# A change to a kernel

A Trainium2 kernel in Tile for eight cores. Each change is traced through the code before it is run; then its result is given, and at the end why.

## The inputs

From the reference program:

~~~python
kernel_name = 'mk_flamingo_gated_d1_seqx_r4_ce8df3'
~~~

The reference program's inputs, by name, type and shape, before any split over the cores:

~~~text
x: bfloat16 [4, 512, 512]
ctx_1024: bfloat16 [4, 512, 256]
g_xattn: bfloat16 [1]
g_ffn: bfloat16 [1]
L0_xattn_in_proj_w: bfloat16 [512, 256]
L0_xattn_conv_w: bfloat16 [512, 4]
L0_xattn_conv_b: bfloat16 [512]
L0_xattn_x_proj_w: bfloat16 [48, 512]
L0_xattn_dt_proj_w: bfloat16 [512, 16]
L0_xattn_dt_proj_b: bfloat16 [512]
L0_xattn_A_log: bfloat16 [512, 16]
L0_xattn_D: bfloat16 [512]
L0_ffn_gate_w: bfloat16 [16, 512]
L0_ffn_w13: bfloat16 [16, 704, 512]
L0_ffn_w2: bfloat16 [16, 512, 352]
L0_ffn_sw13: bfloat16 [1408, 512]
L0_ffn_sw2: bfloat16 [512, 704]
~~~

## The kernel

This version passes the check below.

~~~python
from concourse import mybir
import concourse.bass as bass
from concourse.masks import make_identity
from concourse.replica_groups import get_cc_xor_peer_info
F32 = mybir.dt.float32
BF = mybir.dt.bfloat16
I32 = mybir.dt.int32
ALU = mybir.AluOpType
AF = mybir.ActivationFunctionType
ET = mybir.EngineType
B2 = ("core_a", "core_b")
L = 128
NU = 4
CL = 256
NCH = 2
G = 4
BY_DMA = (8, 0, 1, 2, 3, 4, 5, 6)
BY_PE = (7,)
ORDER = BY_DMA + BY_PE
def input_shard_spec():
    return {
        "x": (B2, None, None),
        "ctx_1024": (B2, None, None),
        "L0_xattn_dt_proj_w": ("hbm", None),
        "L0_xattn_dt_proj_b": ("hbm",),
        "L0_xattn_A_log": ("hbm", None),
        "L0_xattn_D": ("hbm",),
        "L0_ffn_w13": ("hbm", None, None),
        "L0_ffn_w2": ("hbm", None, None),
        "L0_ffn_sw2": (None, "hbm"),
    }
def kernel(tc, ins, outs):
    nc = tc.nc
    out = outs[0]
    pid = nc.partition_id()
    half = pid % 2
    own = half * 256
    oth = 256 - own
    sides = (own, oth)
    x = ins["x"]
    ctx = ins["ctx_1024"]
    w13 = ins["L0_ffn_w13"]
    w2 = ins["L0_ffn_w2"]
    sw13 = ins["L0_ffn_sw13"]
    sw2 = ins["L0_ffn_sw2"]
    inw = ins["L0_xattn_in_proj_w"]
    cwd = ins["L0_xattn_conv_w"]
    cbd = ins["L0_xattn_conv_b"]
    xpd = ins["L0_xattn_x_proj_w"]
    gw = ins["L0_ffn_gate_w"]
    ALL = [list(range(8))]
    def bcast(ap, shape):
        return ap.broadcast_to(shape)
    with tc.sbuf_pool(name="const", bufs=1) as cp, tc.sbuf_pool(name="work", bufs=2) as wp, tc.tile_pool(name="dram", bufs=1, space=bass.MemoryType.DRAM) as dp, tc.psum_pool(name="ps", bufs=1) as pb, tc.manual_schedule(engines={ET.PE, ET.DVE, ET.Activation, ET.Pool, ET.SP}):
        pro_cm = tc.sbuf_pool(name="pro", bufs=1)
        pro = pro_cm.__enter__()
        def s1tile(shape, dt):
            return pb.tile(shape, dt, name="s1", tag="s1", bufs=2)
        def gutile(shape, dt):
            return pb.tile(shape, dt, name="gu", tag="gu", bufs=4)
        identf = pro.tile([128, 128], F32, name="identf")
        make_identity(nc, identf[:])
        ident = cp.tile([128, 128], BF, name="ident")
        nc.vector.tensor_copy(ident[:], identf[:])
        warm = pro.tile([128, 1], F32, name="warm")
        nc.scalar.activation(warm[:], identf[:, 0:1], AF.Tanh)
        cn = pro.tile([128, 4, 256], BF, name="cn")
        wn = pro.tile([128, 4, 256], BF, name="wn")
        cw = pro.tile([128, 4, 4], BF, name="cw")
        cbr = cp.tile([1, 2, 256], BF, name="cbr")
        xpn = pro.tile([48, 2, 256], BF, name="xpn")
        dtn = pro.tile([128, 2, 16], BF, name="dtn")
        dtT = cp.tile([17, 256], BF, name="dtT")
        Al = pro.tile([128, 2, 16], BF, name="Al")
        Dv = pro.tile([128, 2, 1], BF, name="Dv")
        gx = pro.tile([128, 2], BF, name="gx")
        xe = pro.tile([128, 2, 512], BF, name="xe")
        xtok = cp.tile([128, 4, 512], BF, name="xtok")
        gn = pro.tile([16, 512], BF, name="gn")
        nc.sync.dma_start(out=cn[:], in_=ctx[0, :, :].rearrange("(a p) d -> p a d", p=128))
        for i, o in enumerate(sides):
            nc.sync.dma_start(out=wn[:, 2 * i:2 * i + 2, :], in_=inw[bass.ds(o, 256), :].rearrange("(a p) d -> p a d", p=128))
        for i, o in enumerate(sides):
            nc.gpsimd.dma_start(out=cw[:, 2 * i:2 * i + 2, :], in_=cwd[bass.ds(o, 256), :].rearrange("(a p) d -> p a d", p=128))
        for i, o in enumerate(sides):
            nc.gpsimd.dma_start(out=cbr[:, i, :], in_=cbd[bass.ds(o, 256)].rearrange("(o e) -> o e", o=1))
        for i, o in enumerate(sides):
            nc.gpsimd.dma_start(out=xpn[:, i, :], in_=xpd[:, bass.ds(o, 256)])
        nc.sync.dma_start(out=xe[:], in_=x[0, bass.ds(own, 256), :].rearrange("(a p) l -> p a l", p=128))
        nc.sync.dma_start(out=dtn[:], in_=ins["L0_xattn_dt_proj_w"][:, :].rearrange("(a p) r -> p a r", p=128))
        nc.sync.dma_start(out=Al[:], in_=ins["L0_xattn_A_log"][:, :].rearrange("(a p) r -> p a r", p=128))
        nc.sync.dma_start(out=dtT[16:17, :], in_=ins["L0_xattn_dt_proj_b"][:].rearrange("(o e) -> o e", o=1))
        nc.gpsimd.dma_start(out=gx[:, 0:1], in_=ins["g_xattn"][:].rearrange("(o e) -> o e", o=1).broadcast_to([128, 1]))
        nc.gpsimd.dma_start(out=gx[:, 1:2], in_=ins["g_ffn"][:].rearrange("(o e) -> o e", o=1).broadcast_to([128, 1]))
        nc.gpsimd.dma_start(out=Dv[:], in_=ins["L0_xattn_D"][:].rearrange("(a p o) -> p a o", p=128, o=1))
        W13 = [cp.tile([128, 4, 704], BF, name=f"w13_{e}") for e in range(9)]
        W2 = [cp.tile([128, 3, 512], BF, name=f"w2_{e}") for e in range(9)]
        def load_expert(e):
            if e < 8:
                nc.sync.dma_start_transpose(out=W13[e][:], in_=w13[e, :, :])
                s2 = w2[e, :, :]
            else:
                for i in range(2):
                    nc.sync.dma_start_transpose(out=W13[e][:, :, 352 * i:352 * i + 352], in_=sw13[bass.ds(half * 352 + 704 * i, 352), :])
                s2 = sw2[:, :]
            nc.sync.dma_start_transpose(out=W2[e][:, 0:2, :], in_=s2[:, 0:256])
            nc.sync.dma_start_transpose(out=W2[e][:, 2, :], in_=s2[:, 224:352])
        nc.gpsimd.dma_start(out=xtok[:], in_=x[0, :, :].rearrange("(a p) l -> p a l", p=128))
        nc.gpsimd.dma_start(out=gn[0:8, :], in_=gw[bass.ds(half * 8, 8), :])
        nc.gpsimd.dma_start(out=gn[8:16, :], in_=gw[bass.ds(8 - half * 8, 8), :])
        ones = cp.tile([128, 128], BF, name="ones")
        nc.vector.memset(ones[:], 1.0)
        onr = cp.tile([1, 256], BF, name="onr")
        nc.vector.memset(onr[:], 1.0)
        dta = cp.tile([17, 512], BF, name="dta")
        nc.vector.memset(dta[:], 1.0)
        xs = cp.tile([128, 4, 515], BF, name="xs")
        nc.vector.memset(xs[:, :, 0:3], 0.0)
        diag = cp.tile([128, 16, 128], BF, name="diag")
        diagD = cp.tile([128, 2, 128], BF, name="diagD")
        tg = cp.tile([128, 2], F32, name="tg")
        An = cp.tile([128, 2, 16], F32, name="An")
        hT = cp.tile([128, 2, 4, 128], BF, name="hT")
        hTf = hT[:].rearrange("p k a b -> p k (a b)")
        WT = cp.tile([128, 2, 4, 128], BF, name="WT")
        xpT = cp.tile([128, 4, 48], BF, name="xpT")
        gT = cp.tile([128, 4, 16], BF, name="gT")
        U = cp.tile([128, 4, 512], BF, name="U")
        sz = cp.tile([128, 2, 512], BF, name="sz")
        delta = cp.tile([128, 2, 512], F32, name="delta")
        du = cp.tile([128, 2, 512], BF, name="du")
        hlast = cp.tile([128, 2, 16], BF, name="hlast")
        dAs = cp.tile([128, 4, G, CL], F32, name="dAs")
        fa = dAs[:].rearrange("p a g l -> p (a g l)").bitcast(BF).rearrange("p (u r f) -> p u r f", r=8, u=2)
        bcd = dp.tile([NCH, 32, CL], BF, name="bcd")
        yfs = [cp.tile([128, 2, 2, 256], BF, name=f"yf{c}") for c in range(NCH)]
        def ident_b(n):
            return ident[:].rearrange("p (o b) -> p o b", o=1).broadcast_to([128, n, 128])
        def ln_stats_ops(srcs, res, pool):
            n = len(srcs)
            mv = pool.tile([128, n, 2], F32, name="mv")
            sts = [pool.tile([128, 6], F32, name=f"st{i}") for i in range(n)]
            ve = pool.tile([128, n], F32, name="rq_ve")
            hv = pool.tile([128, n], F32, name="rq_hv")
            sh = pool.tile([128, n], I32, name="rq_sh")
            y = pool.tile([128, n], F32, name="rq_y")
            a = pool.tile([128, n], F32, name="rq_a")
            ops = []
            for i in range(n):
                ops.append(lambda i=i: nc.vector.bn_stats(sts[i][:], srcs[i]))
            for i in range(n):
                ops.append(lambda i=i: nc.vector.bn_aggr(mv[:, i, :], sts[i][:]))
            ops.append(lambda: nc.vector.tensor_scalar(ve[:], mv[:, :, 1], 1e-5, None, ALU.add))
            ops.append(lambda: nc.vector.tensor_scalar(sh[:], ve[:].bitcast(I32), 1, None, ALU.arith_shift_right))
            ops.append(lambda: nc.vector.tensor_scalar(hv[:], ve[:], -0.5, None, ALU.mult))
            ops.append(lambda: nc.vector.tensor_scalar(y[:].bitcast(I32), sh[:], -1.0, 1597463007.0, ALU.mult, ALU.add))
            for _ in range(2):
                ops.append(lambda: nc.vector.tensor_tensor(a[:], y[:], y[:], ALU.mult))
                ops.append(lambda: nc.vector.tensor_tensor(a[:], a[:], hv[:], ALU.mult))
                ops.append(lambda: nc.vector.scalar_tensor_tensor(y[:], a[:], 1.5, y[:], ALU.add, ALU.mult))
            res.append((mv, y))
            return ops
        BC = {}
        ready = set()
        bcs = {}
        fill = []
        def pop_fill(k=1):
            for _ in range(k):
                if fill:
                    fill.pop(0)()
        def bc_dma(c, g):
            BCt = wp.tile([128, 2, G, CL], BF, name="BC", bufs=4)
            nc.gpsimd.dma_start(out=BCt[:].rearrange("p s n l -> p s (n l)"), in_=bcd[c, :, :].rearrange("(o s n) l -> o s (n l)", o=1, s=2)[:, :, G * CL * g:G * CL * (g + 1)].broadcast_to([128, 2, G * CL]))
            BC[c, g] = BCt
        def bc_pe(c, g):
            BCt = wp.tile([128, 2, G, CL], BF, name="BC", bufs=4)
            for sd in range(2):
                for q in range(2):
                    p = gutile([128, 2, CL], F32)
                    for j in range(2):
                        row = 16 * sd + g * G + 2 * q + j
                        nc.tensor.matmul(p[:, j, :], ident[0:32, row:row + 1].broadcast_to([32, 128]), bcs[c][:], start=True, stop=True)
                    nc.vector.tensor_copy(BCt[:, sd, 2 * q:2 * q + 2, :], p[:])
            BC[c, g] = BCt
        def pre(cs, n, gs, slow):
            for q in range(0, 4, gs):
                p1 = gutile([128, gs, n], F32)
                for j in range(gs):
                    for k in range(2):
                        nc.tensor.matmul(p1[:, j, :], WT[:, k, q + j, :], hTf[:, k, cs:cs + n], start=(k == 0), stop=(k == 1))
                nc.scalar.activation(xs[:, q:q + gs, 3 + cs:3 + cs + n], p1[:], AF.Copy)
                yield
                p2 = gutile([128, gs, n], F32)
                for j in range(gs):
                    eb = q + j
                    nc.tensor.matmul(p2[:, j, :], cbr[:, eb // 2, 128 * (eb % 2):128 * (eb % 2) + 128], onr[:, 0:n], start=True, stop=False)
                    for k in range(4):
                        nc.tensor.matmul(p2[:, j, :], diag[:, 4 * eb + k, :], xs[:, eb, cs + k:cs + k + n], start=False, stop=(k == 3))
                th = wp.tile([128, gs, n], F32, name="th", bufs=1)
                nc.scalar.activation(th[:], p2[:], AF.Tanh, scale=0.5)
                yield
                if slow:
                    yield
                nc.vector.scalar_tensor_tensor(U[:, q:q + gs, cs:cs + n], th[:], 1.0, p2[:], ALU.add, ALU.mult)
            yield
            p4 = gutile([16, n], F32)
            for eb in range(4):
                nc.tensor.matmul(p4[:], xpT[:, eb, 0:16], U[:, eb, cs:cs + n], start=(eb == 0), stop=(eb == 3))
            p3 = gutile([32, n], F32)
            for eb in range(4):
                nc.tensor.matmul(p3[:], xpT[:, eb, 16:48], U[:, eb, cs:cs + n], start=(eb == 0), stop=(eb == 3))
            nc.scalar.activation(dta[0:16, cs:cs + n], p4[:], AF.Copy)
            bc = wp.tile([32, n], BF, name="bc")
            nc.scalar.activation(bc[:], p3[:], AF.Copy)
            bcs[cs // CL] = bc
            p5 = gutile([128, 2, n], F32)
            for eb in range(2):
                nc.tensor.matmul(p5[:, eb, :], dtT[:, 128 * eb:128 * eb + 128], dta[:, cs:cs + n], start=True, stop=True)
            nc.gpsimd.dma_start(out=bcd[cs // CL, :, :], in_=bc[:])
            yield
            t = wp.tile([128, 2, n], F32, name="sp", bufs=1)
            nc.scalar.activation(t[:], p5[:], AF.Abs)
            nc.scalar.activation(t[:], t[:], AF.Exp, scale=-1.0)
            nc.scalar.activation(t[:], t[:], AF.Ln, bias=1.0)
            yield
            if slow:
                yield
            nc.vector.scalar_tensor_tensor(delta[:, :, cs:cs + n], p5[:], 0.0, t[:], ALU.max, ALU.add)
            nc.vector.scalar_tensor_tensor(du[:, :, cs:cs + n], delta[:, :, cs:cs + n], 0.5, U[:, 0:2, cs:cs + n], ALU.mult, ALU.mult)
            ready.add(cs // CL)
            yield
        def exps(s, hf):
            c, g, eb = s // 8, s % 8 // 2, s % 2
            for j in range(2 * hf, 2 * hf + 2):
                n = g * G + j
                nc.scalar.activation(dAs[:, s % 4, j, :], delta[:, eb, c * CL:c * CL + CL], AF.Exp, scale=An[:, eb, n:n + 1])
        def send_pair(cc, sem, dst, src):
            for arm in tc.SwitchCoreId([ET.Pool], n=128):
                r = arm.logical % 8
                for dx in (0, 1):
                    pi = get_cc_xor_peer_info(arm.logical, dx, node_id_4=arm.node_id_4)
                    ms = [e for e in range(16) if pi.peer_dma_mask >> e & 1]
                    take = ms[0:8] if dx == 0 else ms[-8:]
                    mask = sum(1 << e for e in take)
                    cc.remote_dma(dst[:, r % 2], src[:], remote_sem=sem, pid=pi.peer_pid, routing_id=pi.peer_routing_id, dma_engine_mask=mask)
        def scans():
            pend = []
            yp = {}
            st = {}
            def flush(keep=0):
                while len(pend) > keep:
                    c, eb, hc, last = pend.pop(0)
                    for j in range(2):
                        nc.tensor.matmul(yp[c][:, eb, :], ident[:], hc[:, j, :], start=False, stop=(last and j == 1), skip_group_check=True)
            def gate(c):
                cs = c * CL
                st["cm"] = tc.collective(replica_groups=ALL, shared_outs=[yfs[c][:]], sems=1, alternate_barrier_sems=True)
                st["cc"] = st["cm"].__enter__()
                st["yg"] = wp.tile([128, 2, CL], BF, name="yg", bufs=1)
                nc.vector.scalar_tensor_tensor(st["yg"][:], yp[c][:], tg[:, 0:1], sz[:, :, cs:cs + CL], ALU.mult, ALU.mult)
            def turn(c):
                pt = s1tile([128, 2, 2, 128], BF)
                for tb in range(2):
                    for eb in range(2):
                        nc.tensor.transpose(pt[:, tb, eb, :], st["yg"][:, eb, 128 * tb:128 * tb + 128], ident[:])
                st["ys"] = wp.tile([128, 2, 256], BF, name="ys", bufs=1)
                nc.scalar.activation(st["ys"][:].rearrange("p t (a b) -> p t a b", a=2), pt[:], AF.Copy)
            def close(c):
                st["cc"].wait_inc(st["cc"].sems[0], 16, acquire=[yfs[c][:]])
                st["cm"].__exit__(None, None, None)
            for s in range(8 * NCH):
                c, g, eb = s // 8, s % 8 // 2, s % 2
                cs = c * CL
                db = wp.tile([128, G, CL], BF, name="db")
                h = wp.tile([128, G, CL], BF, name="h", bufs=3)
                for hf in range(2):
                    hx = 2 * (s % 8) + hf
                    if s + 2 < 8 * NCH and (s + 2) // 8 in ready:
                        exps(s + 2, hf)
                    elif s + 2 < 8 * NCH:
                        late.append((s + 2, hf))
                    if hf == 0:
                        nc.vector.tensor_tensor(db[:], du[:, eb:eb + 1, cs:cs + CL].broadcast_to([128, G, CL]), BC[c, g][:, 0, :, :], ALU.mult)
                    if c > 0 and hx == 2:
                        close(c - 1)
                    for j in range(2 * hf, 2 * hf + 2):
                        n = g * G + j
                        init = 0.0 if c == 0 else hlast[:, eb, n:n + 1]
                        nc.vector.tensor_tensor_scan(h[:, j, :], dAs[:, s % 4, j, :], db[:, j, :], init, ALU.mult, ALU.add)
                        pop_fill(5)
                    hc = wp.tile([128, 2, CL], BF, name="hc", bufs=4)
                    (nc.vector if hx >= 14 else nc.gpsimd).tensor_tensor(hc[:], h[:, 2 * hf:2 * hf + 2, :], BC[c, g][:, 1, 2 * hf:2 * hf + 2, :], ALU.mult)
                    if hf == 1 and c + 1 < NCH:
                        nc.gpsimd.tensor_copy(hlast[:, eb, g * G:g * G + G], h[:, :, CL - 1])
                    if hf == 1 and eb == 1 and c + 1 < NCH:
                        want.append((c + 1, g))
                    pend.append((c, eb, hc, hx == 15))
                    if hx == 0:
                        yp[c] = pb.tile([128, 2, CL], F32, name="yp")
                        for e2 in range(2):
                            nc.tensor.matmul(yp[c][:, e2, :], diagD[:, e2, :], U[:, e2, cs:cs + CL], start=(e2 == 0), stop=False, skip_group_check=True)
                    elif hx == 15:
                        flush()
                        gate(c)
                        turn(c)
                        send_pair(st["cc"], st["cc"].sems[0], yfs[c], st["ys"])
                    else:
                        flush(2)
                    yield
            yield
            yield
            close(NCH - 1)
        want = []
        late = []
        def moe(u, mp):
            yf = yfs[u // 2]
            x1 = mp.tile([128, 512], F32, name="x1", bufs=1)
            hn = mp.tile([128, 512], BF, name="hn")
            res = []
            ops = ln_stats_ops([x1[:]], res, mp)
            (mv, rs), = res
            fill.append(lambda: nc.vector.tensor_tensor(x1[:].rearrange("p (a b) -> p a b", a=2), yf[:, :, u % 2, :], xtok[:, u, :].rearrange("p (a b) -> p a b", a=2), ALU.add))
            fill.extend(ops)
            fill.append(lambda: nc.vector.tensor_scalar(hn[:], x1[:], mv[:, 0, 0:1], rs[:], ALU.subtract, ALU.mult))
            yield
            pop_fill(99)
            pt = s1tile([128, 4, 128], BF)
            for k in range(4):
                nc.tensor.transpose(pt[:, k, :], hn[:, 128 * k:128 * k + 128], ident[:])
            hT2 = mp.tile([128, 4, L], BF, name="hT2")
            nc.scalar.activation(hT2[:], pt[:], AF.Copy)
            xh = mp.tile([128, 512], F32, name="xh")
            nc.scalar.activation(xh[:], x1[:], AF.Copy, scale=0.5)
            yield
            pl = s1tile([128, 16], F32)
            for k in range(4):
                nc.tensor.matmul(pl[:], hT2[:, k, :], gT[:, k, :], start=(k == 0), stop=(k == 3))
            t8 = mp.tile([128, 8], F32, name="t8")
            nm = mp.tile([128, 1], F32, name="nm")
            ex = mp.tile([128, 16], F32, name="ex")
            Z = mp.tile([128, 1], F32, name="Z")
            nc.vector.max(t8[:], pl[:])
            nc.vector.tensor_scalar(nm[:], t8[:, 0:1], -1.0, None, ALU.mult)
            nc.scalar.activation(ex[:], pl[:], AF.Exp, bias=nm[:], accum_out=Z[:])
            yield
            me = mp.tile([128, 16], F32, name="me")
            S = mp.tile([128, 1], F32, name="S")
            rd = mp.tile([128, 1], F32, name="rd")
            cm = mp.tile([128, 8], BF, name="cm")
            dg = mp.tile([128, 8, 128], BF, name="dg", bufs=1)
            fill.append(lambda: nc.vector.scalar_tensor_tensor(me[:], pl[:], t8[:, 5:6], ex[:], ALU.is_ge, ALU.mult, accum_out=S[:]))
            fill.append(lambda: nc.vector.scalar_tensor_tensor(rd[:], Z[:], 1e-20, S[:], ALU.mult, ALU.add))
            fill.append(lambda: nc.vector.reciprocal(rd[:], rd[:]))
            fill.append(lambda: nc.vector.tensor_scalar(cm[:], me[:, 0:8], rd[:], None, ALU.mult))
            fill.append(lambda: nc.vector.tensor_tensor(dg[:], ident_b(8), cm[:].rearrange("p (a o) -> p a o", o=1).broadcast_to([128, 8, 128]), ALU.mult))
            yield
            cbc = mp.tile([128, 8, L], BF, name="cbc")
            def spread():
                pop_fill(99)
                for q in range(2):
                    pc = s1tile([128, 4, 128], F32)
                    nc.tensor.matmul(pc[:], ones[:], dg[:, 4 * q:4 * q + 4, :], start=True, stop=True)
                    nc.scalar.activation(cbc[:, 4 * q:4 * q + 4, :], pc[:], AF.Copy)
            state = {}
            def third(idx):
                e = ORDER[idx]
                if idx == 0:
                    state["acc"] = pb.tile([128, 512], F32, name="acc")
                act = state.pop(("act", idx))
                for k in range(3):
                    nc.tensor.matmul(state["acc"][:], act[:, k, :], W2[e][:, k, :], start=(idx == 0 and k == 0), stop=(idx == 8 and k == 2))
            def second(idx):
                sg, uc = state.pop(("su", idx))
                act = mp.tile([128, 3, L], BF, name="act")
                nc.vector.tensor_tensor(act[:], sg[:], uc[:], ALU.mult)
                state["act", idx] = act
            for idx, e in enumerate(ORDER):
                pu = gutile([128, 3, L], F32)
                pg = gutile([128, 3, L], F32)
                for t, base in ((pu, 352), (pg, 0)):
                    for m, i0 in enumerate((0, 128, 224)):
                        for k in range(4):
                            nc.tensor.matmul(t[:, m, :], W13[e][:, k, base + i0:base + i0 + 128], hT2[:, k, :], start=(k == 0), stop=(k == 3))
                us = mp.tile([128, 3, L], BF, name="us")
                nc.scalar.activation(us[:], pu[:], AF.Copy)
                th = mp.tile([128, 3, L], BF, name="tht")
                nc.scalar.activation(th[:], pg[:], AF.Tanh, scale=0.5)
                if e < 8:
                    uc = mp.tile([128, 3, L], BF, name="uc", bufs=3)
                    nc.gpsimd.tensor_tensor(uc[:], us[:], cbc[:, e:e + 1, :].broadcast_to([128, 3, L]), ALU.mult)
                else:
                    uc = us
                if idx >= 1:
                    second(idx - 1)
                if idx >= 2:
                    third(idx - 2)
                if idx == 0:
                    spread()
                yield
                sg = mp.tile([128, 3, L], BF, name="s")
                nc.vector.scalar_tensor_tensor(sg[:], th[:], 1.0, pg[:], ALU.add, ALU.mult)
                state["su", idx] = (sg, uc)
                yield
            second(8)
            third(7)
            yield
            third(8)
            part = mp.tile([128, 512], BF, name="part", bufs=3)
            nc.vector.scalar_tensor_tensor(part[:], state["acc"][:], tg[:, 1:2], xh[:], ALU.mult, ALU.add)
            parts[u] = part
        parts = {}
        def pe_experts(mp):
            def load13(e):
                a = mp.tile([128, 6, 512], BF, name="nat13", bufs=1)
                nc.gpsimd.dma_start(out=a[:, 0:5, :], in_=w13[e, 0:640, :].rearrange("(a p) h -> p a h", p=128))
                nc.gpsimd.dma_start(out=a[0:64, 5, :], in_=w13[e, 640:704, :])
                return a
            def load2(e):
                b = mp.tile([128, 4, 352], BF, name="nat2", bufs=1)
                nc.gpsimd.dma_start(out=b[:], in_=w2[e, :, :].rearrange("(a p) i -> p a i", p=128))
                return b
            a = load13(BY_PE[0])
            b = load2(BY_PE[0])
            yield
            for i, e in enumerate(BY_PE):
                for q in range(3):
                    w = 256 if q < 2 else 192
                    p = s1tile([128, 4, w], BF)
                    for j in range(2):
                        m = 128 if 2 * q + j < 5 else 64
                        for k in range(4):
                            nc.tensor.transpose(p[:, k, 128 * j:128 * j + m], a[0:m, 2 * q + j, 128 * k:128 * k + 128], ident[0:m, 0:m])
                    nc.scalar.activation(W13[e][:, :, 256 * q:256 * q + w], p[:], AF.Copy)
                    if q == 2 and i + 1 < len(BY_PE):
                        a = load13(BY_PE[i + 1])
                    yield
                for q, blocks in enumerate(((0, 128), (224,))):
                    p = s1tile([128, len(blocks), 4, 128], BF)
                    for j, i0 in enumerate(blocks):
                        for k in range(4):
                            nc.tensor.transpose(p[:, j, k, :], b[:, k, i0:i0 + 128], ident[:])
                    nc.scalar.activation(W2[e][:, 2 * q:2 * q + len(blocks), :].rearrange("p a (k b) -> p a k b", k=4), p[:], AF.Copy)
                    if q == 1 and i + 1 < len(BY_PE):
                        b = load2(BY_PE[i + 1])
                    if q == 1:
                        nc.gpsimd.memset(W2[e][0:32, 2, :], 0.0)
                    yield
        fin = []
        def final_send(us, slot):
            cm = tc.collective(replica_groups=ALL, shared_outs=[fa[:, slot + i] for i in range(len(us))], sems=len(us), alternate_barrier_sems=True)
            cc = cm.__enter__()
            for arm in tc.SwitchCoreId([ET.Pool], n=128):
                r = arm.logical % 8
                pi = get_cc_xor_peer_info(arm.logical, r, node_id_4=arm.node_id_4)
                for i, u in enumerate(us):
                    cc.remote_dma(fa[:, slot + i, r], parts[u][:], remote_sem=cc.sems[i], pid=pi.peer_pid, routing_id=pi.peer_routing_id, dma_engine_mask=pi.peer_dma_mask)
            fin.append((cm, cc, us, slot))
        def final_store(mp):
            cm, cc, us, slot = fin.pop()
            for arm in tc.SwitchCoreId([ET.Pool], n=128):
                r = arm.logical % 8
                base = arm.logical - r
                if r == 0:
                    total = sum(get_cc_xor_peer_info(base + q, q, node_id_4=arm.node_id_4).peer_dma_mask.bit_count() for q in range(8))
                    for i in range(len(us)):
                        cc.wait_inc(cc.sems[i], total, acquire=[fa[:, slot + i]])
            cm.__exit__(None, None, None)
            for i, u in enumerate(us):
                fo = mp.tile([128, 4, 512], BF, name="fo", bufs=1)
                pv = fa[:, slot + i].rearrange("p (b h) f -> p b h f", h=2)
                for q in range(2):
                    nc.vector.tensor_tensor(fo[:, 2 * q:2 * q + 2, :], pv[:, 2 * q:2 * q + 2, 0, :], pv[:, 2 * q:2 * q + 2, 1, :], ALU.add)
                    nc.sync.dma_start(out=out[2 * q:2 * q + 2, u * L:u * L + L, :].rearrange("b p f -> p b f"), in_=fo[:, 2 * q:2 * q + 2, :])
        for e in BY_DMA:
            load_expert(e)
        for k in range(2):
            t = gutile([128, 4, 128], BF)
            for lb in range(4):
                nc.tensor.transpose(t[:, lb, :], cn[:, lb, 128 * k:128 * k + 128], ident[:])
            if k == 0:
                nc.vector.tensor_copy(hT[:, k, :, :], t[:])
            else:
                nc.scalar.activation(hT[:, k, :, :], t[:], AF.Copy)
        for k in range(2):
            t = gutile([128, 4, 128], BF)
            for eb in range(4):
                nc.tensor.transpose(t[:, eb, :], wn[:, eb, 128 * k:128 * k + 128], ident[:])
            if k == 0:
                nc.vector.tensor_copy(WT[:, k, :, :], t[:])
            else:
                nc.scalar.activation(WT[:, k, :, :], t[:], AF.Copy)
        for eb in range(4):
            nc.vector.tensor_tensor(diag[:, 4 * eb:4 * eb + 4, :], ident_b(4), cw[:, eb, :].rearrange("p (k o) -> p k o", o=1).broadcast_to([128, 4, 128]), ALU.mult)
        pA = pre(0, 256, 2, False)
        next(pA)
        t = s1tile([128, 4, 48], BF)
        for k in range(4):
            nc.tensor.transpose(t[:, k, :], xpn[:, k // 2, 128 * (k % 2):128 * (k % 2) + 128], ident[0:48, 0:48])
        nc.vector.tensor_scalar(xpT[:], t[:], 0.5, None, ALU.mult)
        t = s1tile([16, 2, 128], BF)
        for k in range(2):
            nc.tensor.transpose(t[:, k, :], dtn[:, k, :], ident[:])
        nc.vector.tensor_copy(dtT[0:16, :].rearrange("p (a b) -> p a b", a=2), t[:])
        nc.scalar.activation(An[:], Al[:], AF.Exp)
        nc.vector.tensor_scalar(An[:], An[:], -1.0, None, ALU.mult)
        next(pA)
        next(pA)
        next(pA)
        nc.scalar.activation(tg[:], gx[:], AF.Tanh)
        next(pA)
        res = []
        for op in ln_stats_ops([xe[:, 0, :], xe[:, 1, :]], res, pro):
            op()
        next(pA)
        for g in range(1, 4):
            bc_dma(0, g)
        pB = pre(256, 256, 2, True)
        next(pA)
        bc_pe(0, 0)
        (mvz, rsz), = res
        zs = []
        for eb in range(2):
            z = pro.tile([128, 512], F32, name="z", bufs=2)
            nc.vector.tensor_scalar(z[:], xe[:, eb, :], mvz[:, eb, 0:1], rsz[:, eb:eb + 1], ALU.subtract, ALU.mult)
            zs.append(z)
        next(pA)
        exps(0, 0)
        exps(0, 1)
        exps(1, 0)
        exps(1, 1)
        Dvf = pro.tile([128, 2], F32, name="Dvf")
        nc.vector.tensor_scalar(Dvf[:], Dv[:, :, 0], 0.5, None, ALU.mult)
        for eb in range(2):
            nc.vector.tensor_scalar(diagD[:, eb, :], ident[:], Dvf[:, eb:eb + 1], None, ALU.mult)
        ths = []
        S = scans()
        dups = list(BY_DMA)
        def clear_dup():
            nc.gpsimd.memset(W2[dups.pop(0)][0:32, 2, :], 0.0)
        def catch_up():
            keep = []
            for s, hf in late:
                if s // 8 in ready:
                    exps(s, hf)
                else:
                    keep.append((s, hf))
            late[:] = keep
        nc.vector.tensor_scalar(tg[:], tg[:], 0.5, None, ALU.mult)
        t = s1tile([128, 4, 16], BF)
        for k in range(4):
            nc.tensor.transpose(t[:, k, :], gn[:, 128 * k:128 * k + 128], ident[0:16, 0:16])
        nc.scalar.activation(gT[:], t[:], AF.Copy)
        for i in range(8):
            if i == 1:
                for eb in range(2):
                    th = pro.tile([128, 512], BF, name="thz", bufs=2)
                    nc.scalar.activation(th[:], zs[eb][:], AF.Tanh, scale=0.5)
                    ths.append(th)
            if i == 4:
                for eb in range(2):
                    nc.vector.scalar_tensor_tensor(sz[:, eb, :], ths[eb][:], 1.0, zs[eb][:], ALU.add, ALU.mult)
            next(pB, None)
            if i in (2, 3, 4, 5, 7):
                clear_dup()
            next(S)
            catch_up()
        pro_cm.__exit__(None, None, None)
        with tc.sbuf_pool(name="moew", bufs=2) as mp:
            heads = {}
            T = pe_experts(mp)
            next(T)
            for i in range(8):
                next(pB, None)
                if i >= 4 and want:
                    bc_dma(*want.pop(0))
                if i >= 3:
                    next(T, None)
                if i in (1, 3, 6):
                    clear_dup()
                next(S)
                catch_up()
            for i in range(6):
                if want:
                    bc_dma(*want.pop(0))
                next(S)
                if i == 1:
                    next(S)
                    heads[0] = moe(0, mp)
                    next(heads[0])
                if i >= 3:
                    next(heads[0])
            alive = True
            clear = [0, 1, 2, 3]
            for u in range(NU):
                for idx in range(9):
                    if idx > 0 or u == 0:
                        next(heads[u])
                    if idx == 0 and u > 0:
                        next(heads[u - 1], None)
                    if u + 1 < NU:
                        if idx == 3:
                            heads[u + 1] = moe(u + 1, mp)
                            next(heads[u + 1])
                        if idx in (5, 6, 7):
                            next(heads[u + 1])
                        if not alive:
                            pop_fill(6)
                    next(T, None)
                    if idx < 4:
                        next(T, None)
                    catch_up()
                    if alive:
                        alive = next(S, "end") != "end"
                    if not alive and clear:
                        q = clear.pop()
                        nc.scalar.activation(dAs[:, q], dAs[:, q], AF.Copy, scale=0.0)
                    next(heads[u])
                    if u == 2 and idx == 1:
                        final_send((0, 1), 0)
                    if (u, idx) in ((2, 5), (3, 6)):
                        final_store(mp)
                    if u == 3 and idx == 1:
                        final_send((2,), 0)
                if u + 1 < NU:
                    next(heads[u + 1])
                next(heads[u])
            next(heads[NU - 1], None)
            final_send((3,), 1)
            final_store(mp)
~~~

## The check

Each version is built for the chip and then run in the instruction-level simulator with its race detector on. The run must end, and the outputs must be finite and agree with the reference within bounds. A version can fail by a data race, a semaphore race, a deadlock, NaN or inf, wrong values, a read of memory that it has not written, or a refusal by the build. The simulator fills memory that was never written with NaN and refuses most reads of bytes that still belong to an earlier tile. Tile gives a tile its slot at its first write; tiles of one tag take their slots in the order in which the code first writes them, while other ready work may be reordered; a deadlock over slots is found when the kernel is built.

## Change 1, to the kernel above

~~~diff
--- before.py
+++ after.py
@@ -281,7 +281,7 @@
                         late.append((s + 2, hf))
                     if hf == 0:
                         nc.vector.tensor_tensor(db[:], du[:, eb:eb + 1, cs:cs + CL].broadcast_to([128, G, CL]), BC[c, g][:, 0, :, :], ALU.mult)
-                    if c > 0 and hx == 2:
+                    if c > 0 and hx == 1:
                         close(c - 1)
                     for j in range(2 * hf, 2 * hf + 2):
                         n = g * G + j
@@ -299,7 +299,7 @@
                         yp[c] = pb.tile([128, 2, CL], F32, name="yp")
                         for e2 in range(2):
                             nc.tensor.matmul(yp[c][:, e2, :], diagD[:, e2, :], U[:, e2, cs:cs + CL], start=(e2 == 0), stop=False, skip_group_check=True)
-                    elif hx == 15:
+                    elif hx == 15 and c + 1 < NCH:
                         flush()
                         gate(c)
                         turn(c)
@@ -307,6 +307,13 @@
                     else:
                         flush(2)
                     yield
+            flush()
+            yield
+            gate(NCH - 1)
+            yield
+            turn(NCH - 1)
+            yield
+            send_pair(st["cc"], st["cc"].sems[0], yfs[NCH - 1], st["ys"])
             yield
             yield
             close(NCH - 1)
@@ -471,6 +478,11 @@
                 for q in range(2):
                     nc.vector.tensor_tensor(fo[:, 2 * q:2 * q + 2, :], pv[:, 2 * q:2 * q + 2, 0, :], pv[:, 2 * q:2 * q + 2, 1, :], ALU.add)
                     nc.sync.dma_start(out=out[2 * q:2 * q + 2, u * L:u * L + L, :].rearrange("b p f -> p b f"), in_=fo[:, 2 * q:2 * q + 2, :])
+        def keep_warm(k):
+            t = s1tile([128, 4, 128], F32)
+            for _ in range(k):
+                nc.tensor.matmul(t[:], ident[:], ident_b(4), start=True, stop=True)
+        keep_warm(4)
         for e in BY_DMA:
             load_expert(e)
         for k in range(2):
@@ -481,6 +493,7 @@
                 nc.vector.tensor_copy(hT[:, k, :, :], t[:])
             else:
                 nc.scalar.activation(hT[:, k, :, :], t[:], AF.Copy)
+        keep_warm(1)
         for k in range(2):
             t = gutile([128, 4, 128], BF)
             for eb in range(4):
@@ -489,10 +502,12 @@
                 nc.vector.tensor_copy(WT[:, k, :, :], t[:])
             else:
                 nc.scalar.activation(WT[:, k, :, :], t[:], AF.Copy)
+        keep_warm(2)
         for eb in range(4):
             nc.vector.tensor_tensor(diag[:, 4 * eb:4 * eb + 4, :], ident_b(4), cw[:, eb, :].rearrange("p (k o) -> p k o", o=1).broadcast_to([128, 4, 128]), ALU.mult)
         pA = pre(0, 256, 2, False)
         next(pA)
+        keep_warm(2)
         t = s1tile([128, 4, 48], BF)
         for k in range(4):
             nc.tensor.transpose(t[:, k, :], xpn[:, k // 2, 128 * (k % 2):128 * (k % 2) + 128], ident[0:48, 0:48])
@@ -508,6 +523,11 @@
         next(pA)
         nc.scalar.activation(tg[:], gx[:], AF.Tanh)
         next(pA)
+        Dvf = pro.tile([128, 2], F32, name="Dvf")
+        nc.vector.tensor_scalar(Dvf[:], Dv[:, :, 0], 0.5, None, ALU.mult)
+        for eb in range(2):
+            nc.vector.tensor_scalar(diagD[:, eb, :], ident[:], Dvf[:, eb:eb + 1], None, ALU.mult)
+        nc.vector.tensor_scalar(tg[:], tg[:], 0.5, None, ALU.mult)
         res = []
         for op in ln_stats_ops([xe[:, 0, :], xe[:, 1, :]], res, pro):
             op()
@@ -519,19 +539,11 @@
         bc_pe(0, 0)
         (mvz, rsz), = res
         zs = []
-        for eb in range(2):
-            z = pro.tile([128, 512], F32, name="z", bufs=2)
-            nc.vector.tensor_scalar(z[:], xe[:, eb, :], mvz[:, eb, 0:1], rsz[:, eb:eb + 1], ALU.subtract, ALU.mult)
-            zs.append(z)
         next(pA)
         exps(0, 0)
         exps(0, 1)
         exps(1, 0)
         exps(1, 1)
-        Dvf = pro.tile([128, 2], F32, name="Dvf")
-        nc.vector.tensor_scalar(Dvf[:], Dv[:, :, 0], 0.5, None, ALU.mult)
-        for eb in range(2):
-            nc.vector.tensor_scalar(diagD[:, eb, :], ident[:], Dvf[:, eb:eb + 1], None, ALU.mult)
         ths = []
         S = scans()
         dups = list(BY_DMA)
@@ -545,7 +557,6 @@
                 else:
                     keep.append((s, hf))
             late[:] = keep
-        nc.vector.tensor_scalar(tg[:], tg[:], 0.5, None, ALU.mult)
         t = s1tile([128, 4, 16], BF)
         for k in range(4):
             nc.tensor.transpose(t[:, k, :], gn[:, 128 * k:128 * k + 128], ident[0:16, 0:16])
@@ -553,10 +564,15 @@
         for i in range(8):
             if i == 1:
                 for eb in range(2):
+                    z = pro.tile([128, 512], F32, name="z", bufs=2)
+                    nc.vector.tensor_scalar(z[:], xe[:, eb, :], mvz[:, eb, 0:1], rsz[:, eb:eb + 1], ALU.subtract, ALU.mult)
+                    zs.append(z)
+            if i == 2:
+                for eb in range(2):
                     th = pro.tile([128, 512], BF, name="thz", bufs=2)
                     nc.scalar.activation(th[:], zs[eb][:], AF.Tanh, scale=0.5)
                     ths.append(th)
-            if i == 4:
+            if i == 5:
                 for eb in range(2):
                     nc.vector.scalar_tensor_tensor(sz[:, eb, :], ths[eb][:], 1.0, zs[eb][:], ALU.add, ALU.mult)
             next(pB, None)
@@ -579,16 +595,19 @@
                     clear_dup()
                 next(S)
                 catch_up()
-            for i in range(6):
+            for i in range(2):
                 if want:
                     bc_dma(*want.pop(0))
                 next(S)
-                if i == 1:
-                    next(S)
-                    heads[0] = moe(0, mp)
-                    next(heads[0])
-                if i >= 3:
-                    next(heads[0])
+            heads[0] = moe(0, mp)
+            next(heads[0])
+            pop_fill(99)
+            next(heads[0])
+            if want:
+                bc_dma(*want.pop(0))
+            next(S)
+            next(heads[0])
+            next(heads[0])
             alive = True
             clear = [0, 1, 2, 3]
             for u in range(NU):
@@ -605,6 +624,8 @@
                             next(heads[u + 1])
                         if not alive:
                             pop_fill(6)
+                    if want:
+                        bc_dma(*want.pop(0))
                     next(T, None)
                     if idx < 4:
                         next(T, None)
~~~

### Trace

1. Hunks in order.
- `close(c - 1)` moves from `hx == 2` to `hx == 1`. It touches `yfs[0]` and the first collective's semaphore.
- The `hx == 15` branch now runs only when `c + 1 < NCH`. The last chunk's flush, `gate`, `turn` and `send_pair` move behind the loop, with a yield after each.
- `keep_warm` is new: tag `s1`, [128, 4, 128] F32, called with 4, 1, 2 and 2 matmuls.
- `Dvf`, `diagD` and the halving of `tg` move earlier.
- `z`, `thz` and `sz` move to i = 1, 2 and 5 of the first loop.
- The six-trip loop with its extra `next(S)` becomes two trips plus one later `next(S)`. `moe(0)` starts between them, with a `pop_fill(99)`.
- The expert loop gains `if want: bc_dma(...)`.

2. `close(0)`. Is the collective open when it closes? `gate(0)` opens it at s = 7, hf = 1, and `send_pair` follows in the same half step. `close(0)` now runs at s = 8, hf = 1, two half steps later. Each core issues its send before its own wait, so this wait needs only sends that already precede it. It closes on `send_pair(st["cc"], ...)`, which still runs for c = 0 because 0 + 1 < 2.

3. `keep_warm`. The tile is 4·128·4 = 2048 bytes, one bank, in a tag that `pc` already uses at that size. The operands are BF in SBUF, `ident` stationary and `ident_b(4)` moving, giving 512 columns. `ident` is written by `nc.vector.tensor_copy(ident[:], identf[:])` before the first call. Nothing reads the tile, and every matmul has `start=True`. The next user of the slot is again a TensorE write, and the Trainium skill's TensorE page says matmuls start and complete in program order. Banks are 2 + 4 + `yp` + `acc` = 8, as before.

4. `Dvf`, `diagD`, `tg`. `Dv` is loaded by an early DMA and `ident` exists. `tg` is halved after `nc.scalar.activation(tg[:], gx[:], AF.Tanh)`, which stays one `next(pA)` earlier. Its readers, `gate` and `part`, come much later. No reader loses its writer here.

5. `z` and `sz`. `mvz` and `rsz` are unpacked before the loop. `z` is written at i = 1, `thz` at i = 2, `sz` at i = 5, all before `pro_cm.__exit__`. The first reader of `sz` is `gate(0)`, at the sixteenth `next(S)`. In order.

6. `BC` for chunk 1. `want` receives (1,0), (1,1), (1,2), (1,3) at half steps 3, 7, 11 and 15. The second loop pops three at i = 4, 5, 6, and finds nothing at i = 7 because (1,3) is appended inside that trip. The two-trip loop pops (1,3) at i = 0, and it is needed from half step 28. The new pops in the expert loop find an empty list.

7. `moe(0)`. Its x1 operation reads `yfs[0]`. Half steps 16 and 17 are emitted in the two-trip loop, and 17 contains `close(0)`, so the read follows the acquire. `moe(0)` receives four `next` calls before the expert loop, as before, so `spread` and the experts remain aligned with the head's yields.

8. Now the position of `scans` in the expert loop. There are 16 values of s with two yields each, so half steps 0 to 31.
- Before the change: 8 + 8 + 7 = 23 half steps are emitted ahead of the expert loop. u = 0 takes 23 to 31. The two bare yields fall on u = 1, idx 0 and 1, and `close(1)` on u = 1, idx 2. `moe(2)` is created at u = 1, idx 3, one trip later.
- After the change: 8 + 8 + 3 = 19 are emitted ahead. u = 0 takes 19 to 27. u = 1 takes 28, 29, 30, 31 at idx 0 to 3. Then flush falls on idx 4, `gate(1)` on idx 5, `turn(1)` on idx 6, `send_pair` on idx 7, a bare yield on idx 8, and `close(1)` on u = 2, idx 0.

9. Does anything delay `moe(2)` to match? The condition `if idx == 3: heads[u + 1] = moe(u + 1, mp)` lies outside every hunk and stays. At u = 1, idx 3, `moe(2)` takes `yf = yfs[u // 2]`, which is `yfs[1]`, and its first `next` appends the operation adding `yf[:, :, u % 2, :]` and `xtok`. In the same trip `next(S)` runs half step 31, whose two scans each call `pop_fill(5)`. The x1 operation heads this group of fill, so it is emitted there. If older entries still held it back, `moe(2)` itself calls `pop_fill(99)` on its next resume, at u = 1, idx 5.

10. Who writes `yfs[1]` by then? Its only writer is `send_pair(st["cc"], st["cc"].sems[0], yfs[NCH - 1], st["ys"])`, together with the peer's, emitted at u = 1, idx 7. The acquire is in `close(1)` at u = 2, idx 0. At idx 5 the heads run before `next(S)`, so even `gate(1)`, which opens the collective, comes later. There is no memset of `yfs`. The VectorE operation therefore reads a tile that nothing has written. The dependency tracking can only order a read behind writes already traced, so no wait can save it. Tile assigns the slot at the first write, and here a read precedes any write.

11. A second place follows from the same shift. `if not alive and clear` now starts at u = 2, idx 0, and clears `dAs` quarters 3, 2, 1, 0 at idx 0 to 3. `fa` is a view of `dAs`: slot 0 is quarters 0 and 1, slot 1 is quarters 2 and 3. `final_send((0, 1), 0)` runs at u = 2, idx 1, before quarters 1 and 0 are zeroed at idx 2 and 3. Peers' partial sums may be arriving in slot 0 while ScalarE reads and zeroes it. Before the change the clears fell on u = 1, idx 2 to 5, ahead of the send. This would be a race or lost data, but it comes later in the program.

12. Weighing. The early read of `yfs[1]` is certain in every schedule, since the code emits reader before writer, and it is met first. The clearing of `fa` under an open collective is a later fault. The forecast is a failure on a read of never-written memory at the x1 operation of `moe(2)`.

Verdict before the run: it reads memory that it has not written, or goes out of bounds (chance of passing: 3 in 100).

### Result

The version read memory that it had not written, or went out of bounds.

~~~text
concourse.bass_interp.WorkerFailure: Worker process crashed during simulation: 1 (exit code 1), 2 (exit code 1), 3 (exit code 1), 4 (exit code 1), 5 (exit code 1), 6 (exit code 1), 7 (exit code 1), 8 (exit code 1)
Worker 1 raised RuntimeError: Attempt to read data for sbuf tensor yf1_200 (id: 59) accessed memory that's uninitialized
(The other workers' errors are in this exception's `raised`, and on stderr.)
~~~

## Trying a fix

Steps 8 to 10 found it: `yf1_200` is `yfs[1]`, read uninitialized by the x1 operation of `moe(2)` on all 8 workers, before `send_pair`. One cure is to let `scans` end before u = 1, idx 5, by doubling its pace in u = 1; this also cures the late clears of step 11.

~~~diff
--- before.py
+++ after.py
@@ -633,4 +633,6 @@
                     if alive:
                         alive = next(S, "end") != "end"
+                    if alive and u == 1:
+                        alive = next(S, "end") != "end"
                     if not alive and clear:
                         q = clear.pop()
~~~

In u = 1 the half steps end at idx 1, flush and `gate(1)` fall on idx 2, `turn` and send on idx 3, `close(1)` on idx 4. No fill is popped between idx 3 and the resume at idx 5, so x1 follows the acquire. The four clears take idx 4 to 7, before `final_send`. The risk left is a slot or collective order that the crash hid; buffer counts are unchanged, so passing is likely. Chance of passing: 87 in 100.

The patched version passed the check.

The run confirms that `close(1)` before the x1 read clears the error, and that nothing else then fails the check; the patched version was not run on a chip. This is a cure. It gives up the spacing of one scan step per trip in u = 1. The `idx == 3` start of `moe` still does not test for the close. "on all 8 workers" is too wide: all 8 crashed, but only worker 1's error is printed.

## Why change 1 failed

What `cc.wait_inc` does decides the case: as called here, it announces a count, and holds this core's later accesses of the acquired buffers. It does not hold a read earlier in the code. After the change the x1 read of `yfs[1]` is emitted at u = 1, idx 3, the send at u = 1, idx 7, and `close(1)` at u = 2, idx 0. Before the change, `close(1)` at u = 1, idx 2 stood ahead of the creation of `moe(2)` at idx 3. A chip could add stale bytes into x1 (not run).

The trace in hindsight. The forecast reached the real cause. Steps 8 to 10 decided it, and a recount gives the same trips.

Step 11's second fault, zeroing `dAs` quarters 1 and 0 after `final_send((0, 1), 0)`, is not settled by the runs: the failing version stopped at the earlier read. The patched version does not have it, since its clears fall on u = 1, idx 4 to 7, and the send comes at u = 2, idx 1.

To carry over. When a change alters how many generator steps run before or inside a fixed-index loop, recount the trip on which each remote buffer's send and `wait_inc` are emitted. Compare it with the trip that emits the first read, because an acquire orders only later accesses.
